# A change to a kernel

A Trainium2 kernel in raw Bass. Each change is traced through the code before it is run; then its result is given, and at the end why.

## The inputs

From the reference program:

~~~python
kernel_name = 'mk_xattn_ffn_d1_seqx_r4_51f25f'
~~~

The reference program's inputs, by name, type and shape:

~~~text
x: float32 [4, 512, 512]
itok_BxS_13_99985: int32 [4, 512]
ctx_2048: float32 [4, 512, 512]
L0_ffn_router_w: float32 [8, 512]
L0_ffn_wg: float32 [8, 512, 512]
L0_ffn_wu: float32 [8, 512, 512]
L0_ffn_wd: float32 [8, 512, 512]
~~~

## The kernel

This version passes the check below. Parts that the changes do not touch are left out, as marked.

~~~python
from contextlib import ExitStack
import concourse.bass as bass
from concourse import mybir
ALU = mybir.AluOpType
ACT = mybir.ActivationFunctionType
X = mybir.AxisListType.X
F32 = mybir.dt.float32
F32R = mybir.dt.float32r
BF16 = mybir.dt.bfloat16
F16 = mybir.dt.float16
I16 = mybir.dt.int16
I32 = mybir.dt.int32
U32 = mybir.dt.uint32
P = 128
N = 2048
D = 512
K = D // P
TILES = N // P
E1, E2 = 4, 8
B1 = TILES + E1 - 1
B2 = TILES + E2 - 1
MATS = 3 * E2
ID_STEP = 25000 // E1
EPS = 1e-5
QMAX = 127.0
MAGIC = 12582912.0
ROW = D + 4
SCALE_COL, OFFSET_COL, STEP_COL, CUBE_COL = range(D, D + 4)
LATE = 2
MADE = 10
DVE_COLS = 1024
RING = 4
WARM_UP1, WARM_UP2 = 20, 9
class At:
    def __init__(self, first, stride=0, turn=None):
        self.first, self.stride, self.turn = first, stride, turn
    def __add__(self, n):
        return At(self.first + n, self.stride, self.turn)
    def __sub__(self, n):
        return self + -n
    def __mul__(self, n):
        return At(self.first * n, self.stride * n, self.turn)
    def __floordiv__(self, n):
        assert self.stride % n == 0
        return At(self.first // n, self.stride // n, self.turn)
    def __mod__(self, n):
        assert self.stride % n == 0
        return self.first % n
    def __ge__(self, n):
        return self.first >= n
    @property
    def v(self):
        return self.first if self.turn is None else self.turn * self.stride + self.first
    def within(self, low, high, turns=1):
        if self.turn is not None:
            assert low <= self.first, (low, self.first)
            return True
        return low <= self.first < high
def run_ticks(eng, first, last, loop_first, unroll, turns, tick):
    for t in range(first, loop_first):
        tick(At(t))
    with eng.Fori(0, turns) as turn:
        for u in range(unroll):
            tick(At(loop_first + u, unroll, turn))
    for t in range(loop_first + unroll * turns, last + 1):
        tick(At(t))
T1_FIRST, T1_LAST, T1_LOOP, T1_UNROLL, T1_TURNS = -2, B1 + 2, 5, 4, 3
T2_FIRST, T2_LAST, T2_LOOP, T2_UNROLL, T2_TURNS = -2, B2 + 3, 4, 4, 4
assert T1_LOOP + T1_UNROLL * T1_TURNS + 1 <= B1
assert T2_LOOP + T2_UNROLL * T2_TURNS + 2 <= B2
def moe_program(nc, x_in, tokens_in, ctx_in, router_in, weights_in, out):
    with ExitStack() as whole:
        stack = [whole]
        def sb(name, shape, dt):
            return stack[-1].enter_context(nc.sbuf_tensor(name, shape, dt))
        def sem(name):
            return whole.enter_context(nc.semaphore(name))
        x1_rows = nc.dram_tensor("x1_rows", [N, ROW], F32).ap()
        bank = [whole.enter_context(nc.psum_tensor(f"bank{i}", [P, D], F32)) for i in range(8)]
        ternary = sb("ternary", [P, MATS * K * D], BF16)
        ident = sb("ident", [P, P], F32)
        before = sb("before", [P, P], F32)
        ones = sb("ones", [P, P], F32)
        iota_i = sb("iota_i", [P, P], I32)
        iota = sb("iota", [P, P], F32)
        iota16 = sb("iota16", [P, P], F16)
        half_powers = sb("half_powers", [P, 2], F32)
        token1 = sb("token1", [P, TILES], F32)
        token1_i = sb("token1_i", [P, TILES], I32)
        token_ids = sb("token_ids", [P, TILES], I32)
        at_least = sb("at_least", [P, (E1 + 1) * TILES], F32)
        member1 = sb("member1", [P, E1 * TILES], F32)
        member2 = sb("member2", [P, E2 * B1], F32)
        scan = sb("scan", [P, E2 * B2], F32)
        earlier = sb("earlier", [P, E2 * B1], F32)
        placed = sb("placed", [P, E2 * B2], F32)
        place = sb("place", [P, B1], F32)
        place_block = sb("place_block", [P, B1], F32)
        place_row = sb("place_row", [P, B1], F32)
        small = sb("small", [P, 10, E2], F32)
        table1 = sb("table1", [P, B1], F32)
        valid1 = sb("valid1", [P, B1], F32)
        choice = sb("choice", [P, B1], F32)
        pad = sb("pad", [P, B2], F32)
        gather1 = sb("gather1", [P, B1], I32)
        store1 = sb("store1", [P, B1], I32)
        gather2 = sb("gather2", [P, B2], I32)
        store2 = sb("store2", [P, B2], I32)
# ... lines 109 to 126 left out
        def sort_vector(dve, link, member, n_exp, n_tiles, n_blocks, tokens, experts, gather, store, hots, lap,
                        meanwhile, before_rows):
            width = n_exp * n_tiles
            m = member[:, 0:width]
            m3 = m.rearrange("p (e t) -> p e t", e=n_exp)
            blocks, blocks_sum, excess, excess_sum, start, lift, part = (small[:, i, 0:n_exp] for i in range(7))
            count_ps = bank[7][:, 256:256 + n_exp]
            dve.tensor_reduce(part, m3, X, ALU.add)
            link(dve.tensor_tensor_scan(scan[:, 0:width], ones_wide[:, 0:width], m, 0.0, ALU.mult, ALU.add))
            link(dve.tensor_tensor(earlier[:, 0:width], scan[:, 0:width], m, ALU.subtract))
            dve.sem_inc(sorting, 1)
            meanwhile()
            dve.wait_ge(sort_pe, 2 * lap + 1)
            link(dve.tensor_scalar(blocks, count_ps, 1.0 / P, 0.5 - 0.5 / P, ALU.mult, ALU.add))
            link(dve.tensor_scalar(blocks, blocks, MAGIC, MAGIC, ALU.add, ALU.subtract))
            link(dve.scalar_tensor_tensor(excess, blocks, float(P), count_ps, ALU.mult, ALU.subtract))
            dve.tensor_tensor_scan(blocks_sum, ones[:, 0:n_exp], blocks, 0.0, ALU.mult, ALU.add)
            link(dve.tensor_tensor_scan(excess_sum, ones[:, 0:n_exp], excess, 0.0, ALU.mult, ALU.add))
            dve.tensor_tensor(start, blocks_sum, blocks, ALU.subtract)
            link(dve.tensor_tensor(lift, excess_sum, excess, ALU.subtract))
            wide = [P, n_exp, n_tiles]
            rank3 = bank[7][:, 0:width].rearrange("p (e t) -> p e t", e=n_exp)
            placed3 = placed[:, 0:width].rearrange("p (e t) -> p e t", e=n_exp)
            link(dve.tensor_tensor(placed3, rank3, small[:, 5, 0:n_exp, None].to_broadcast(wide), ALU.add))
            link(dve.tensor_tensor(placed3, placed3, m3, ALU.mult))
            link(dve.tensor_reduce(place[:, 0:n_tiles], placed[:, 0:width].rearrange("p (e t) -> p t e", e=n_exp),
                                   X, ALU.add))
            link(dve.tensor_scalar(place_block[:, 0:n_tiles], place[:, 0:n_tiles], 1.0 / P, 0.5 / P - 0.5,
                                   ALU.mult, ALU.add))
            link(dve.tensor_scalar(place_block[:, 0:n_tiles], place_block[:, 0:n_tiles], MAGIC, MAGIC,
                                   ALU.add, ALU.subtract))
            dve.scalar_tensor_tensor(place_row[:, 0:n_tiles], place_block[:, 0:n_tiles], -float(P),
                                     place[:, 0:n_tiles], ALU.mult, ALU.add).then_inc(placing, 1)
            row_hot, block_hot = hots
            wide = [P, n_tiles, n_blocks]
            link(dve.tensor_tensor(block_hot[:, :, 0:n_blocks], iota[:, None, 0:n_blocks].to_broadcast(wide),
                                   place_block[:, 0:n_tiles, None].to_broadcast(wide), ALU.is_equal))
            dve.tensor_tensor(block_hot[:, :, 0:n_blocks], block_hot[:, :, 0:n_blocks],
                              tokens[:, 0:n_tiles, None].to_broadcast(wide), ALU.mult)
            before_rows()
            dve.wait_ge(placing, lap + 1)
            for t in range(pool_tiles(n_tiles), n_tiles):
                dve.tensor_scalar(row_hot[:, t, :], iota16[:, :], place_row[:, t:t + 1], None, ALU.is_equal)\
                    .then_inc(hot_ready, 1)
            table_ps = bank[6][:, 0:n_blocks]
            dve.wait_ge(sort_pe, 2 * lap + 2)
            link(dve.tensor_scalar(pad[:, 0:n_blocks], table_ps, 0.0, None, ALU.is_equal))
            link(dve.scalar_tensor_tensor(gather[:, 0:n_blocks], table_ps, -1.0, pad[:, 0:n_blocks],
                                          ALU.add, ALU.add))
            dve.sem_inc(sorted_sem[lap], 1)
            wide = [P, n_blocks, n_exp - 1]
            started = scan[:, 0:n_blocks * (n_exp - 1)].rearrange("p (b e) -> p b e", b=n_blocks)
            link(dve.tensor_tensor(started, iota[:, 0:n_blocks, None].to_broadcast(wide),
                                   small[:, 4:5, 1:n_exp].to_broadcast(wide), ALU.is_ge))
            link(dve.tensor_reduce(expert_f[:, 0:n_blocks], started, X, ALU.add))
            link(dve.tensor_copy(experts[:, 0:n_blocks], expert_f[:, 0:n_blocks]))
            dve.sem_inc(experts_ready, 1)
            link(dve.scalar_tensor_tensor(pad[:, 0:n_blocks], pad[:, 0:n_blocks], float(2 * N), table_ps,
                                          ALU.mult, ALU.add))
            link(dve.tensor_scalar(store[:, 0:n_blocks], pad[:, 0:n_blocks], -1.0, None, ALU.add))
        def pool_tiles(n_tiles):
            return n_tiles * 2 // 7
        def sort_pool(pool, n_tiles, hots, lap):
            pool.wait_ge(placing, lap + 1)
            for t in range(pool_tiles(n_tiles)):
                pool.tensor_scalar(hots[0][:, t, :], iota16[:, :], place_row[:, t:t + 1], None, ALU.is_equal)\
                    .then_inc(pool_hot_ready, 1)
        def warm_up(pe, n):
            for _ in range(n):
                pe.matmul(bank[3][:, :], iota16[:, :], iota16[:, None, :].to_broadcast([P, K, P]), start=True, stop=True)
        def sort_tensor(pe, member, n_exp, n_tiles, n_blocks, hots, tiles_before, lap, meanwhile):
            width = n_exp * n_tiles
            pe.wait_ge(sorting, lap + 1)
            pe.matmul(bank[7][:, 0:width], before[:, :], member[:, 0:width], start=True, stop=False)
            pe.matmul(bank[7][:, 0:width], ones[:, 0:P], earlier[:, 0:width], start=False, stop=True)
            pe.matmul(bank[7][:, 256:256 + n_exp], ones[:, 0:P], small[:, 6, 0:n_exp], start=True,
                      stop=True).then_inc(sort_pe, 1)
            meanwhile()
            row_hot, block_hot = hots
            n_pool = pool_tiles(n_tiles)
            for i in range(n_tiles - n_pool):
                pe.wait_ge(hot_ready, tiles_before - pool_tiles(tiles_before) + i + 1)
                last = pe.matmul(bank[6][:, 0:n_blocks], row_hot[:, n_pool + i, :], block_hot[:, n_pool + i, 0:n_blocks],
                                 start=(i == 0), stop=(i >= n_pool and i == n_tiles - n_pool - 1))
                if i < n_pool:
                    pe.wait_ge(pool_hot_ready, pool_tiles(tiles_before) + i + 1)
                    last = pe.matmul(bank[6][:, 0:n_blocks], row_hot[:, i, :], block_hot[:, i, 0:n_blocks],
                                     start=False, stop=(i == n_tiles - n_pool - 1))
            last.then_inc(sort_pe, 1)
        ones_wide = sb("ones_wide", [P, E2 * B1], F32)
        staged = [sb(f"staged{i}", [P, K * D], F32) for i in range(2)]
# ... lines 218 to 220 left out
        abs_ready, mean_ready, tern, tern_act = (sem(n) for n in ("abs_ready", "mean_ready", "tern", "tern_act"))
        mean_ps = bank[6]
        def step_inverse(dve, b):
            dve.wait_ge(step_ready, (b * 2 + 2).v)
            dve.reciprocal(ln2[b % 2][:, 8:9], row[b % 2][:, STEP_COL:STEP_COL + 1]).then_inc(step_inv, 1)
        def mean_of(dve, m):
            one = bass.ds(m.v, 1)
            dve.wait_ge(mean_ready, (m + 1).v)
            dve.tensor_scalar(w_mean[:, one], mean_ps[:, bass.ds((m + 64).v, 1)], 1.0 / (D * D), EPS,
                              ALU.mult, ALU.max).then_inc(tern, 1)
        def scale_of(dve, m):
            one = bass.ds(m.v, 1)
            dve.wait_ge(tern, (m * 4 + 1).v)
            dve.reciprocal(w_scale[:, one], w_mean[:, one]).then_inc(tern, 1)
        def scale_part(dve, m):
            one = bass.ds(m.v, 1)
            dve.wait_ge(tern, (m * 4 + 2).v)
            dve.tensor_scalar(ternary[:, bass.ds((m * (K * D)).v, DVE_COLS)].bitcast(I16),
                              staged[m % 2][:, 0:DVE_COLS], w_scale[:, one], None,
                              ALU.mult).then_inc(tern, 1)
        def sum_abs(m):
            nc.scalar.wait_ge(staged_in[m % 2], ((m // 2) * 16 + 16).v)
            nc.scalar.activation(ternary[:, bass.ds((m * (K * D)).v, K * D)], staged[m % 2][:, :], ACT.Abs,
                                 accum_out=abs_sum[:, bass.ds(m.v, 1)]).then_inc(abs_ready, 1)
        def sum_mean(pe, m):
            pe.wait_ge(abs_ready, (m + 1).v)
            if m >= 1:
                pe.wait_ge(tern, (m * 4 - 3).v)
            else:
                pe.wait_ge(table_read, 1)
            pe.matmul(mean_ps[:, bass.ds((m + 64).v, 1)], ones[:, 0:P], abs_sum[:, bass.ds(m.v, 1)],
                      start=True, stop=True).then_inc(mean_ready, 1)
        def cut(dve, m, scaled):
            cols = bass.ds((m * (K * D)).v, K * D)
            dve.wait_ge(tern, scaled.v)
            dve.wait_ge(tern_act, (m + 1).v)
            dve.tensor_scalar(ternary[:, cols], ternary[:, cols].bitcast(I16), 1.0, -1.0,
                              ALU.min, ALU.max).then_inc(tern, 1)
        block = whole.enter_context(nc.Block())
        with ExitStack() as inner:
# ... lines 261 to 282 left out
            def spare(matrix, n, dt):
                first = matrix * K * D
                return ternary[:, first:first + n].bitcast(dt)
# ... lines 286 to 301 left out
            router_sum_ready, router_mean_ready, centred = (
                sem(n) for n in ("router_sum_ready", "router_mean_ready", "centred"))
            hT_ps, pT_ps, x1T_ps, y_ps = bank[0], bank[1], bank[2], bank[3]
            a_ps = [bank[4], bank[5]]
            logits_ps = bank[7]
            @block.sync
            def _(sp):
# ... lines 309 to 312 left out
                def load(m):
                    if m >= 2:
                        sp.wait_ge(tern, (m * 4 - 5).v)
                        sp.wait_ge(tern_act, (m - 1).v)
                    sp.dma_start(staged[m % 2][:, :], weights_in[bass.ds(m.v, 1)].rearrange("a p n -> (a p) n"))\
                      .then_inc(staged_in[m % 2], 16)
# ... lines 319 to 326 left out
            def _(pool):
# ... lines 328 to 331 left out
                pool.memset(before[:, :], 0.0).then_inc(made, 1)
                pool.memset(ident[:, :], 0.0).then_inc(made, 1)
                pool.memset(half_powers[:, 0:1], -0.5).then_inc(made, 1)
                pool.memset(half_powers[:, 1:2], 0.5).then_inc(made, 1)
                pool.wait_ge(made, 8)
                pool.affine_select(before[:, :], before[:, :], [[-1, P]], ALU.is_ge, 1.0, base=0,
                                   channel_multiplier=1).then_inc(made, 1)
                pool.affine_select(ident[:, :], ident[:, :], [[-1, P]], ALU.not_equal, 1.0, base=0,
                                   channel_multiplier=1).then_inc(made, 1)
                def gather(b):
                    if b >= RING:
                        pool.wait_ge(x1_ready, (b - (RING - 1)).v)
                        pool.sem_inc(pool_passed, 1)
                    pool.tensor_copy(gather_at[b % RING][:, :], gather1[:, bass.ds(b.v, 1)])\
                        .then_inc(gather_at_ready, 1)
                    pool.wait_ge(gather_at_ready, (b + 1).v)
                    pool.sem_inc(pool_passed, 1)
                    pool.indirect_dma_start(x[b % RING][:, :], None, x_in,
                                            bass.IndirectOffsetOnAxis(ap=gather_at[b % RING][:, :], axis=0),
                                            bounds_check=N - 1, oob_is_err=False)\
                        .then_inc(x_in_sem[b % RING], 16)
                def tick(t):
                    b = t + 1
                    if b.within(0, B1):
# ... lines 356 to 359 left out
                        pool.sem_inc(pool_passed, 1)
                        pool.tensor_scalar(s[:, 0:1], mv1[b % 2][:, 1:2], EPS, None, ALU.add).then_inc(norm1, 1)
                        pool.wait_ge(norm1, (b * 3 + 1).v)
                        pool.sem_inc(pool_passed, 1)
# ... lines 364 to 408 left out
                    if b.within(0, B1):
                        s = ln2[b % 2]
                        pool.wait_ge(squares_ready, (b + 1).v)
                        pool.sem_inc(pool_passed, 1)
                        pool.tensor_scalar(s[:, 3:4], s[:, 2:3], 1.0 / D, EPS, ALU.mult, ALU.add).then_inc(norm2, 1)
                        pool.wait_ge(norm2, (b * 2 + 1).v)
                        pool.wait_ge(largest_ready, (b + 1).v)
# ... lines 416 to 430 left out
            def _(act):
                act.preload_act_table(ACT.Silu)
                for e in range(E1):
                    act.wait_ge(ctx_in_sem[e], 16)
                    nc.scalar.activation(ctx_hi[:, e * K * D:(e + 1) * K * D], ctx_raw[e], ACT.Copy)\
                        .then_inc(ctx_hi_ready, 1)
                def scale_part(m):
                    act.wait_ge(tern, (m * 4 + 2).v)
                    nc.scalar.activation(
                        ternary[:, bass.ds((m * (K * D) + DVE_COLS).v, K * D - DVE_COLS)].bitcast(I16),
                        staged[m % 2][:, DVE_COLS:], ACT.Copy, scale=w_scale[:, bass.ds(m.v, 1)])\
                        .then_inc(tern_act, 1)
                def tick(t):
                    b = t - 1
                    if b.within(0, B1):
                        act.wait_ge(pT_ready, (b + 1).v)
                        nc.scalar.activation(pT_hi[:, :], pT_ps[:, :], ACT.Copy).then_inc(pT_hi_ready, 1)
                    b = t - 2
                    if b.within(0, B1):
# ... lines 450 to 452 left out
                        s = ln2[b % 2]
                        nc.scalar.activation(squares[:, :], row[b % 2][:, 0:D], ACT.Square, bias=s[:, 1:2],
                                             accum_out=s[:, 2:3]).then_inc(squares_ready, 1)
                    b = t + 1
                    if b.within(0, B1):
# ... lines 458 to 460 left out
                        s = ln1[b % 2]
                        nc.scalar.activation(h[:, :], x[b % RING][:, :], ACT.Identity, bias=s[:, 2:3],
                                             scale=s[:, 1:2]).then_inc(h_ready, 1)
                    b = t
# ... lines 465 to 470 left out
                    if b.within(0, B1):
                        act.wait_ge(x1T_ready, (b + 1).v)
                        if b >= 1:
                            act.wait_ge(logits_ready, b.v)
                        nc.scalar.activation(x1T[:, :], x1T_ps[:, :], ACT.Copy).then_inc(x1T_copied, 1)
                    b = t + 1
                    if b.within(0, B1):
                        act.wait_ge(hT_ready, (b + 1).v)
                        if b >= 1:
                            act.wait_ge(a_ready, b.v)
                        nc.scalar.activation(hT_hi[:, :], hT_ps[:, :], ACT.Copy).then_inc(hT_hi_ready, 1)
                    m = t
                    if m.within(0, MATS - LATE):
                        scale_part(m)
                    m = t + 1
                    if m.within(0, MATS):
                        sum_abs(m)
                run_ticks(act, T1_FIRST, T1_LAST, T1_LOOP, T1_UNROLL, T1_TURNS, tick)
            @block.vector
            def _(dve):
                chain = sem("chain1")
                count = [0]
                def link(ins):
                    count[0] += 1
                    ins.then_inc(chain, 1)
                    dve.wait_ge(chain, count[0])
                dve.wait_ge(made, MADE)
                dve.wait_ge(inputs_in, 32)
                dve.tensor_copy(iota[:, :], iota_i[:, :])
                dve.tensor_copy(iota16[:, :], iota_i[:, :])
                link(dve.tensor_copy(token1[:, :], token1_i[:, :]))
                dve.memset(at_least[:, 0:TILES], 1.0)
                dve.memset(at_least[:, E1 * TILES:], 0.0)
                for e in range(1, E1):
                    last = dve.tensor_scalar(at_least[:, e * TILES:(e + 1) * TILES], token_ids[:, :],
                                             float(e * ID_STEP), None, ALU.is_ge)
                link(last)
                link(dve.tensor_tensor(member1[:, :], at_least[:, 0:E1 * TILES], at_least[:, TILES:], ALU.subtract))
                def centre_router():
                    router3 = router[:, :].rearrange("p (k e) -> p k e", k=K)
                    dve.wait_ge(router_mean_ready, 1)
                    link(dve.tensor_scalar(router_sum[:, :], logits_ps[:, 0:E2], 1.0 / D, None, ALU.mult))
                    dve.tensor_tensor(router3, router3, router_sum[:, None, :].to_broadcast([P, K, E2]),
                                      ALU.subtract).then_inc(centred, 1)
                dve.tensor_reduce(router_sum[:, :], router[:, :].rearrange("p (k e) -> p e k", k=K), X,
                                  ALU.add).then_inc(router_sum_ready, 1)
                sort_vector(dve, link, member1, E1, TILES, B1, token1, expert1, gather1, store1, hots1, 0,
                            centre_router, lambda: None)
                link(dve.tensor_copy(table1[:, :], bank[6][:, 0:B1]))
                dve.sem_inc(table_read, 1)
                link(dve.tensor_scalar(valid1[:, :], table1[:, :], 0.0, None, ALU.is_gt))
                def low_halves(e):
                    cols = slice(e * K * D, (e + 1) * K * D)
                    dve.wait_ge(ctx_hi_ready, e + 1)
                    dve.tensor_tensor(ctx_lo[:, cols], ctx_raw[e], ctx_hi[:, cols].bitcast(F32),
                                      ALU.subtract).then_inc(ctx_lo_ready, 1)
                def tick(t):
                    b = t - 2
                    if b.within(0, B1):
# ... lines 530 to 532 left out
                        dve.scalar_tensor_tensor(row[b % 2][:, 0:D], y_ps[:, :], 1.0, x[b % RING][:, :], ALU.mult,
                                                 ALU.add, accum_out=ln2[b % 2][:, 0:1]).then_inc(x1_ready, 1)
                    b = t - 3
                    if b.within(0, B1):
# ... lines 537 to 558 left out
                    if b.within(0, B1):
                        dve.wait_ge(pT_hi_ready, (b + 1).v)
                        if b >= 1:
                            dve.wait_ge(y_ready, b.v)
                        dve.tensor_tensor(pT_lo[:, :], pT_ps[:, :], pT_hi[:, :].bitcast(F32), ALU.subtract)\
                            .then_inc(pT_lo_ready, 1)
                    b = t - 2
# ... lines 566 to 581 left out
                    if b.within(0, B1):
                        dve.wait_ge(hT_hi_ready, (b + 1).v)
                        dve.tensor_tensor(hT_lo[:, :], hT_ps[:, :], hT_hi[:, :].bitcast(F32), ALU.subtract)\
                            .then_inc(hT_lo_ready, 1)
                    b = t + 2
# ... lines 587 to 610 left out
            def _(pe):
# ... lines 612 to 616 left out
                sort_tensor(pe, member1, E1, TILES, B1, hots1, 0, 0, lambda: None)
                def transpose(ps, src):
                    for k in range(K):
                        last = pe.transpose(ps[:, k * P:(k + 1) * P], src[:, k * P:(k + 1) * P], ident[:, :])
                    return last
                def expert_of(b):
                    return pe.value_load(expert1[0:1, bass.ds(b.v, 1)], min_val=0, max_val=E1 - 1)
                def product(ps, hi, lo, e):
                    pairs = [(hi, ctx_hi), (hi, ctx_lo), (lo, ctx_hi)]
                    for n, (left, right) in enumerate(pairs):
                        for k in range(K):
                            last = pe.matmul(ps[:, :], left[:, k * P:(k + 1) * P],
                                             right[:, bass.ds(e * (K * D) + k * D, D)],
                                             start=(n == 0 and k == 0), stop=(n == 2 and k == K - 1))
                    return last
                def tick(t):
                    b = t - 1
# ... lines 634 to 663 left out
                    if b.within(0, B1):
                        e = expert_of(b)
                        pe.wait_ge(pT_lo_ready, (b + 1).v)
                        if b >= 1:
                            pe.wait_ge(x1_ready, b.v)
                        product(y_ps, pT_hi, pT_lo, e).then_inc(y_ready, 1)
                    b = t - 2
                    if b.within(0, B1):
                        pe.wait_ge(x1T_copied, (b + 1).v)
                        if b >= 1:
                            pe.wait_ge(routed, (b * 2).v)
                        for k in range(K):
                            last = pe.matmul(logits_ps[:, 0:E2], x1T[:, k * P:(k + 1) * P],
                                             router[:, k * E2:(k + 1) * E2], start=(k == 0), stop=(k == K - 1))
                        last.then_inc(logits_ready, 1)
                pe.wait_ge(experts_ready, 1)
                tick(At(T1_FIRST))
                warm_up(pe, WARM_UP1)
                run_ticks(pe, T1_FIRST + 1, T1_LAST, T1_LOOP, T1_UNROLL, T1_TURNS, tick)
            stack.pop()
        with ExitStack() as inner:
            stack.append(inner)
            row_hot2 = sb("row_hot2", [P, B1, P], F16)
            block_hot2 = sb("block_hot2", [P, B1, B2], F16)
            hots2 = (row_hot2, block_hot2)
            x1 = sb("x1_slots", [P, B2 * ROW], F32)
            t8 = [sb(f"t8_{i}", [P, D], F32) for i in range(2)]
            qT = [sb(f"qT{i}", [P, D], BF16) for i in range(2)]
            relu = sb("relu", [P, D], F32)
            relu2 = sb("relu2", [P, D], F32)
            prod = [sb(f"prod{i}", [P, D], F32) for i in range(2)]
            r8 = sb("r8", [P, D], F32)
            rT = [sb(f"rT{i}", [P, D], BF16) for i in range(2)]
            fac = [sb(f"fac{i}", [P, 6], F32) for i in range(2)]
            magic = sb("magic", [P, 1], F32)
            gu_mean = sb("gu_mean", [P, E2], F32)
            gu_block = sb("gu_block", [P, B2], F32)
            d_block = sb("d_block", [P, B2], F32)
            out_scale = sb("out_scale", [P, B2], F32)
            d_mean = sb("d_mean", [P, E2], F32)
            x1_in = [sem(f"x1_in{i}") for i in range(2)]
            t8_ready, tT_ready, qT_ready = (sem(n) for n in ("t8_ready", "tT_ready", "qT_ready"))
            g_ready, u_ready, relu_ready, relu2_ready = (sem(n) for n in ("g_ready", "u_ready", "relu_ready", "relu2_ready"))
            size_ready, amax_ready = sem("size_ready"), sem("amax_ready")
            prod_ready, factors, r8_ready, rT_ps_ready, rT_ready = (
                sem(n) for n in ("prod_ready", "factors", "r8_ready", "rT_ps_ready", "rT_ready"))
            d_ready, out_ready, out_done = sem("d_ready"), sem("out_ready"), sem("out_done")
            g_ps, u_ps = [bank[0], bank[1]], [bank[2], bank[3]]
            tT_ps = [bank[4], bank[7]]
            rT_ps, d_ps = bank[5], bank[6]
            def row_of(b, first, n):
                return x1[:, bass.ds((b * ROW + first).v, n)]
            @block.gpsimd
            def _(pool):
                sort_pool(pool, B1, hots2, 1)
                for i in range(2):
                    pool.wait_ge(row_out[i], 16 * ((B1 - i + 1) // 2))
                pool.wait_ge(sorted2, 1)
                for b in range(B2):
                    if b >= 2:
                        pool.wait_ge(x1_in[b % 2], 16 * (b // 2))
                    pool.indirect_dma_start(x1[:, b * ROW:(b + 1) * ROW], None, x1_rows,
                                            bass.IndirectOffsetOnAxis(ap=gather2[:, b:b + 1], axis=0),
                                            bounds_check=N - 1, oob_is_err=False).then_inc(x1_in[b % 2], 16)
                for b in range(B2):
                    pool.wait_ge(out_ready, b + 1)
                    pool.indirect_dma_start(out, bass.IndirectOffsetOnAxis(ap=store2[:, b:b + 1], axis=0),
                                            x1[:, b * ROW:b * ROW + D], None,
                                            bounds_check=N - 1, oob_is_err=False).then_inc(out_done, 16)
                pool.wait_ge(out_done, 16 * B2)
            @block.scalar
            def _(act):
                def late_part(i):
                    m = MATS - LATE + i
                    act.wait_ge(late, 2 * i + 2)
                    nc.scalar.activation(ternary[:, m * K * D:(m + 1) * K * D].bitcast(I16), staged[m % 2][:, :],
                                         ACT.Copy, scale=w_scale[:, m:m + 1]).then_inc(tern_act, 1)
                late_part(0)
                sum_abs(At(MATS - 1))
                late_part(1)
                def tick(t):
                    b = t + 2
                    if b.within(0, B2):
                        act.wait_ge(x1_in[b % 2], ((b // 2) * 16 + 16).v)
                        if b >= 2:
                            act.wait_ge(tT_ready, (b - 1).v)
                        nc.scalar.activation(t8[b % 2][:, :], row_of(b, 0, D), ACT.Identity,
                                             bias=row_of(b, OFFSET_COL, 1),
                                             scale=row_of(b, SCALE_COL, 1)).then_inc(t8_ready, 1)
                    b = t
                    if b.within(0, B2):
                        act.wait_ge(g_ready, (b + 1).v)
                        if b >= 1:
                            act.wait_ge(relu2_ready, b.v)
                        nc.scalar.activation(relu[:, :], g_ps[b % 2][:, :], ACT.Relu).then_inc(relu_ready, 1)
                        act.wait_ge(relu_ready, (b + 1).v)
                        if b >= 1:
                            act.wait_ge(prod_ready, b.v)
                        nc.scalar.activation(relu2[:, :], relu[:, :], ACT.Square).then_inc(relu2_ready, 1)
                    b = t - 2
                    if b.within(0, B2):
                        act.wait_ge(rT_ps_ready, (b + 1).v)
                        if b >= 2:
                            act.wait_ge(d_ready, (b - 1).v)
                        nc.scalar.activation(rT[b % 2][:, :], rT_ps[:, :], ACT.Copy, bias=-MAGIC)\
                            .then_inc(rT_ready, 1)
                    b = t - 1
                    if b.within(0, B2):
                        act.wait_ge(factors, (b * 4 + 4).v)
                        if b >= 1:
                            act.wait_ge(rT_ps_ready, b.v)
                        nc.scalar.activation(r8[:, :], prod[b % 2][:, :], ACT.Identity, bias=magic[:, :],
                                             scale=fac[b % 2][:, 3:4]).then_inc(r8_ready, 1)
                run_ticks(act, T2_FIRST, T2_LAST, T2_LOOP, T2_UNROLL, T2_TURNS, tick)
            @block.vector
            def _(dve):
                chain = sem("chain2")
                count = [0]
                def link(ins):
                    count[0] += 1
                    ins.then_inc(chain, 1)
                    dve.wait_ge(chain, count[0])
                dve.wait_ge(chosen, B1)
                member3 = member2[:, :].rearrange("p (e t) -> p e t", e=E2)
                wide = [P, E2, B1]
                link(dve.tensor_tensor(member3, iota[:, 0:E2, None].to_broadcast(wide),
                                       choice[:, None, :].to_broadcast(wide), ALU.is_equal))
                link(dve.tensor_tensor(member3, member3, valid1[:, None, :].to_broadcast(wide), ALU.mult))
                means = w_mean[:, :].rearrange("p (e k) -> p k e", k=3)
                def last_steps():
                    step_inverse(dve, At(B1 - 1))
                    m = At(MATS - LATE - 1)
                    mean_of(dve, m)
                    scale_of(dve, m)
                    scale_part(dve, m)
                def late_scale(i):
                    one = slice(MATS - LATE + i, MATS - LATE + i + 1)
                    dve.wait_ge(mean_ready, MATS - LATE + i + 1)
                    dve.tensor_scalar(w_mean[:, one], bank[5][:, i:i + 1], 1.0 / (D * D), EPS, ALU.mult, ALU.max)\
                        .then_inc(late, 1)
                    dve.wait_ge(late, 2 * i + 1)
                    dve.reciprocal(w_scale[:, one], w_mean[:, one]).then_inc(late, 1)
                sort_vector(dve, link, member2, E2, B1, B2, table1, expert2, gather2, store2, hots2, 1,
                            last_steps, lambda: late_scale(0))
                late_scale(1)
                dve.memset(magic[:, :], MAGIC)
                link(dve.tensor_tensor(gu_mean[:, :], means[:, 0, :], means[:, 0, :], ALU.mult))
                dve.wait_ge(late, 4)
                dve.tensor_scalar(d_mean[:, :], means[:, 2, :], 1.0 / (QMAX * QMAX), None, ALU.mult)
                link(dve.scalar_tensor_tensor(gu_mean[:, :], gu_mean[:, :], QMAX, means[:, 1, :],
                                              ALU.mult, ALU.mult))
                cut(dve, At(MATS - LATE - 1), At(4 * (MATS - LATE) - 1))
                def late_cut(i):
                    m = MATS - LATE + i
                    dve.wait_ge(tern_act, m + 1)
                    cols = slice(m * K * D, (m + 1) * K * D)
                    dve.tensor_scalar(ternary[:, cols], ternary[:, cols].bitcast(I16), 1.0, -1.0,
                                      ALU.min, ALU.max).then_inc(late, 1)
                late_cut(0)
                wide = [P, B2, E2]
                is_expert = scan[:, 0:B2 * E2].rearrange("p (b e) -> p b e", b=B2)
                picked = placed[:, 0:B2 * E2].rearrange("p (b e) -> p b e", b=B2)
                link(dve.tensor_tensor(is_expert, iota[:, None, 0:E2].to_broadcast(wide),
                                       expert_f[:, 0:B2, None].to_broadcast(wide), ALU.is_equal))
                for mean, by_block in ((gu_mean, gu_block), (d_mean, d_block)):
                    link(dve.tensor_tensor(picked, is_expert, mean[:, None, :].to_broadcast(wide), ALU.mult))
                    link(dve.tensor_reduce(by_block[:, :], picked, X, ALU.add))
                late_cut(1)
                def tick(t):
                    b = t - 1
                    if b.within(0, B2):
                        dve.wait_ge(prod_ready, (b + 1).v)
                        dve.tensor_reduce(fac[b % 2][:, 0:1], prod[b % 2][:, :], X, ALU.max,
                                          apply_absolute_value=True).then_inc(amax_ready, 1)
                    b = t - 4
                    if b.within(0, B2):
                        dve.wait_ge(d_ready, (b + 1).v)
                        dve.wait_ge(factors, (b * 4 + 4).v)
                        dve.scalar_tensor_tensor(row_of(b, 0, D), d_ps[:, :], out_scale[:, bass.ds(b.v, 1)], row_of(b, 0, D),
                                                 ALU.mult, ALU.add).then_inc(out_ready, 1)
                    b = t - 1
                    if b.within(0, B2):
                        f = fac[b % 2]
                        dve.wait_ge(amax_ready, (b + 1).v)
                        dve.wait_ge(size_ready, (b + 1).v)
                        dve.tensor_scalar(f[:, 2:3], f[:, 0:1], f[:, 1:2], QMAX * EPS, ALU.mult, ALU.max)\
                            .then_inc(factors, 1)
                    b = t
                    if b.within(0, B2):
                        dve.tensor_scalar(fac[b % 2][:, 1:2], row_of(b, CUBE_COL, 1), gu_block[:, bass.ds(b.v, 1)], None,
                                          ALU.mult).then_inc(size_ready, 1)
                    b = t - 1
                    if b.within(0, B2):
                        f = fac[b % 2]
                        dve.wait_ge(factors, (b * 4 + 1).v)
                        dve.reciprocal(f[:, 4:5], f[:, 2:3]).then_inc(factors, 1)
                        dve.tensor_scalar(out_scale[:, bass.ds(b.v, 1)], f[:, 2:3], d_block[:, bass.ds(b.v, 1)], None,
                                          ALU.mult).then_inc(factors, 1)
                        dve.wait_ge(factors, (b * 4 + 2).v)
                        dve.tensor_scalar(f[:, 3:4], f[:, 1:2], f[:, 4:5], QMAX, ALU.mult, ALU.mult)\
                            .then_inc(factors, 1)
                    b = t + 1
                    if b.within(0, B2):
                        dve.wait_ge(tT_ready, (b + 1).v)
                        if b >= 2:
                            dve.wait_ge(u_ready, (b - 1).v)
                        dve.tensor_scalar(qT[b % 2][:, :], tT_ps[b % 2][:, :], MAGIC, MAGIC, ALU.add, ALU.subtract)\
                            .then_inc(qT_ready, 1)
                    b = t
                    if b.within(0, B2):
                        dve.wait_ge(u_ready, (b + 1).v)
                        dve.wait_ge(relu2_ready, (b + 1).v)
                        if b >= 2:
                            dve.wait_ge(r8_ready, (b - 1).v)
                        dve.tensor_tensor(prod[b % 2][:, :], u_ps[b % 2][:, :], relu2[:, :], ALU.mult)\
                            .then_inc(prod_ready, 1)
                run_ticks(dve, T2_FIRST, T2_LAST, T2_LOOP, T2_UNROLL, T2_TURNS, tick)
            @block.tensor
            def _(pe):
                def late_mean(i):
                    m = MATS - LATE + i
                    pe.wait_ge(abs_ready, m + 1)
                    if i >= 1:
                        pe.wait_ge(late, 2 * i)
                    pe.matmul(bank[5][:, i:i + 1], ones[:, 0:P], abs_sum[:, m:m + 1], start=True,
                              stop=True).then_inc(mean_ready, 1)
                sort_tensor(pe, member2, E2, B1, B2, hots2, TILES, 1,
                            lambda: late_mean(0))
                late_mean(1)
                def transpose(ps, src):
                    for k in range(K):
                        last = pe.transpose(ps[:, k * P:(k + 1) * P], src[:, k * P:(k + 1) * P], ident[:, :])
                    return last
                def product(ps, left, e, kind):
                    for k in range(K):
                        last = pe.matmul(ps[:, :], left[:, k * P:(k + 1) * P],
                                         ternary[:, bass.ds(e * (3 * K * D) + (kind * K + k) * D, D)],
                                         start=(k == 0), stop=(k == K - 1))
                    return last
                def expert_of(b):
                    return pe.value_load(expert2[0:1, bass.ds(b.v, 1)], min_val=0, max_val=E2 - 1)
                def tick(t):
                    e, e_down = (expert_of(b) if b.within(0, B2) else None for b in (t, t - 3))
                    b = t + 1
                    if b.within(0, B2):
                        pe.wait_ge(t8_ready, (b + 1).v)
                        if b >= 2:
                            pe.wait_ge(qT_ready, (b - 1).v)
                        transpose(tT_ps[b % 2], t8[b % 2]).then_inc(tT_ready, 1)
                    b = t
                    if b.within(0, B2):
                        pe.wait_ge(qT_ready, (b + 1).v)
                        if b >= 2:
                            pe.wait_ge(prod_ready, (b - 1).v)
                        if b.turn is None and b.first == 0:
                            pe.wait_ge(tern, 4 * (MATS - LATE))
                            pe.wait_ge(late, 3 * LATE)
                        product(g_ps[b % 2], qT[b % 2], e, 0).then_inc(g_ready, 1)
                        product(u_ps[b % 2], qT[b % 2], e, 1).then_inc(u_ready, 1)
                    b = t - 2
                    if b.within(0, B2):
                        pe.wait_ge(r8_ready, (b + 1).v)
                        if b >= 1:
                            pe.wait_ge(rT_ready, b.v)
                        transpose(rT_ps, r8).then_inc(rT_ps_ready, 1)
                    b = t - 3
                    if b.within(0, B2):
                        pe.wait_ge(rT_ready, (b + 1).v)
                        if b >= 1:
                            pe.wait_ge(out_ready, b.v)
                        product(d_ps, rT[b % 2], e_down, 2).then_inc(d_ready, 1)
                pe.wait_ge(experts_ready, 2)
                warm_up(pe, WARM_UP2)
                run_ticks(pe, T2_FIRST, T2_LAST, T2_LOOP, T2_UNROLL, T2_TURNS, tick)
            stack.pop()
def kernel(x, itok_BxS_13_99985, ctx_2048, L0_ffn_router_w, L0_ffn_wg, L0_ffn_wu, L0_ffn_wd):
# ... lines 940 to 942 left out
    def chunked(w):
        n = w.shape[0]
        w = w.transpose(0, 2, 1).reshape(n, K, P, w.shape[1])
        return np.ascontiguousarray(w.transpose(0, 2, 1, 3).reshape(n, P, -1))
# ... lines 947 to 955 left out
    args = [nc.dram_tensor(name, a.shape, mybir.dt.from_np(a.dtype), kind="ExternalInput").ap()
            for name, a in arrays.items()]
    out = nc.dram_tensor("out_rows", (N, D), F32, kind="ExternalOutput").ap()
# ... lines 959 to 962 left out
~~~

## The check

Each version is built for the chip and then run in the instruction-level simulator with its race detector on. The run must end, and the outputs must be finite and agree with the reference within bounds. A version can fail by a data race, a semaphore race, a deadlock, NaN or inf, wrong values, a read of memory that it has not written, or a refusal by the build. The simulator fills memory that was never written with NaN and refuses most reads of bytes that still belong to an earlier tile.

## Change 1, to the kernel above

~~~diff
--- before.py
+++ after.py
@@ -687,15 +687,15 @@
             block_hot2 = sb("block_hot2", [P, B1, B2], F16)
             hots2 = (row_hot2, block_hot2)
             x1 = sb("x1_slots", [P, B2 * ROW], F32)
-            t8 = [sb(f"t8_{i}", [P, D], F32) for i in range(2)]
+            t8 = [sb(f"t8_{i}", [P, D], I16) for i in range(2)]
             qT = [sb(f"qT{i}", [P, D], BF16) for i in range(2)]
             relu = sb("relu", [P, D], F32)
             relu2 = sb("relu2", [P, D], F32)
             prod = [sb(f"prod{i}", [P, D], F32) for i in range(2)]
-            r8 = sb("r8", [P, D], F32)
+            r8 = sb("r8", [P, D], I16)
             rT = [sb(f"rT{i}", [P, D], BF16) for i in range(2)]
             fac = [sb(f"fac{i}", [P, 6], F32) for i in range(2)]
-            magic = sb("magic", [P, 1], F32)
+            ident16 = sb("ident16", [P, P], BF16)
             gu_mean = sb("gu_mean", [P, E2], F32)
             gu_block = sb("gu_block", [P, B2], F32)
             d_block = sb("d_block", [P, B2], F32)
@@ -709,8 +709,8 @@
                 sem(n) for n in ("prod_ready", "factors", "r8_ready", "rT_ps_ready", "rT_ready"))
             d_ready, out_ready, out_done = sem("d_ready"), sem("out_ready"), sem("out_done")
             g_ps, u_ps = [bank[0], bank[1]], [bank[2], bank[3]]
-            tT_ps = [bank[4], bank[7]]
-            rT_ps, d_ps = bank[5], bank[6]
+            tT_ps = [bank[i][:, 0:D // 2].bitcast(BF16) for i in (4, 7)]
+            rT_ps, d_ps = bank[5][:, 0:D // 2].bitcast(BF16), bank[6]
             def row_of(b, first, n):
                 return x1[:, bass.ds((b * ROW + first).v, n)]
             @block.gpsimd
@@ -765,14 +765,14 @@
                         act.wait_ge(rT_ps_ready, (b + 1).v)
                         if b >= 2:
                             act.wait_ge(d_ready, (b - 1).v)
-                        nc.scalar.activation(rT[b % 2][:, :], rT_ps[:, :], ACT.Copy, bias=-MAGIC)\
+                        nc.scalar.activation(rT[b % 2][:, :], bank[5][:, 0:D // 2].bitcast(I16), ACT.Copy)\
                             .then_inc(rT_ready, 1)
                     b = t - 1
                     if b.within(0, B2):
                         act.wait_ge(factors, (b * 4 + 4).v)
                         if b >= 1:
                             act.wait_ge(rT_ps_ready, b.v)
-                        nc.scalar.activation(r8[:, :], prod[b % 2][:, :], ACT.Identity, bias=magic[:, :],
+                        nc.scalar.activation(r8[:, :], prod[b % 2][:, :], ACT.Copy,
                                              scale=fac[b % 2][:, 3:4]).then_inc(r8_ready, 1)
                 run_ticks(act, T2_FIRST, T2_LAST, T2_LOOP, T2_UNROLL, T2_TURNS, tick)
             @block.vector
@@ -806,7 +806,7 @@
                 sort_vector(dve, link, member2, E2, B1, B2, table1, expert2, gather2, store2, hots2, 1,
                             last_steps, lambda: late_scale(0))
                 late_scale(1)
-                dve.memset(magic[:, :], MAGIC)
+                dve.tensor_copy(ident16[:, :], ident[:, :])
                 link(dve.tensor_tensor(gu_mean[:, :], means[:, 0, :], means[:, 0, :], ALU.mult))
                 dve.wait_ge(late, 4)
                 dve.tensor_scalar(d_mean[:, :], means[:, 2, :], 1.0 / (QMAX * QMAX), None, ALU.mult)
@@ -867,8 +867,7 @@
                         dve.wait_ge(tT_ready, (b + 1).v)
                         if b >= 2:
                             dve.wait_ge(u_ready, (b - 1).v)
-                        dve.tensor_scalar(qT[b % 2][:, :], tT_ps[b % 2][:, :], MAGIC, MAGIC, ALU.add, ALU.subtract)\
-                            .then_inc(qT_ready, 1)
+                        dve.tensor_copy(qT[b % 2][:, :], tT_ps[b % 2].bitcast(I16)).then_inc(qT_ready, 1)
                     b = t
                     if b.within(0, B2):
                         dve.wait_ge(u_ready, (b + 1).v)
@@ -892,7 +891,8 @@
                 late_mean(1)
                 def transpose(ps, src):
                     for k in range(K):
-                        last = pe.transpose(ps[:, k * P:(k + 1) * P], src[:, k * P:(k + 1) * P], ident[:, :])
+                        last = pe.transpose(ps[:, k * P:(k + 1) * P], src[:, k * P:(k + 1) * P].bitcast(BF16),
+                                            ident16[:, :])
                     return last
                 def product(ps, left, e, kind):
                     for k in range(K):
~~~

### Trace

1. Hunks in order.
 - Hunk 1: `t8` (two slots) and `r8` go from F32 to I16, still [P, 512]. `magic` [P, 1] is removed. `ident16` [P, 128] BF16 is new.
 - Hunk 2: `tT_ps` becomes the first 256 fp32 columns of banks 4 and 7 seen as 512 BF16. `rT_ps` is the same view of bank 5.
 - Hunk 3: ACT reads bank 5 as I16 with plain Copy, and writes `r8` with Copy and a scale.
 - Hunk 4: `dve.tensor_copy(ident16, ident)` replaces the memset of `magic`.
 - Hunk 5: `qT` is a copy from `tT_ps` seen as I16, in place of add and subtract of MAGIC.
 - Hunk 6: `pe.transpose` takes `src` bitcast to BF16 and `ident16`.

2. Shapes and space. 256 fp32 columns are 1024 bytes, which hold 512 BF16; slices k*128..(k+1)*128 are 256 bytes each, all within one 2 KiB bank. SBUF: the two `t8` slots fall from 4096 to 2048 bytes and `r8` from 2048 to 1024, while `ident16` adds 256. The total shrinks.

3. Are the 2-byte PSUM writes legal? The Trainium skill's PSUM page states that transposes write the input dtype uncast, and that 2-byte transposes write paired slots in one 4-byte word; with unit step and an aligned even run every element lands at its own address. Here each slice starts at a multiple of 256 bytes with 128 elements. The output, the source view and the identity are all BF16. VectorE and ScalarE only read these narrow views, at 2-byte multiples, and `qT` and `rT` go to SBUF. Legal on the printed operands.

4. Does rounding survive? Formerly MAGIC rounded after the transpose; now the write to I16 rounds. The passing code already converts scaled weights to I16 in `scale_part` and then clamps them to -1..1, so a rounding conversion is what it relies on. The exact quantization range comes from `SCALE_COL` and `OFFSET_COL`, whose writers are left out. No failure follows from the printed lines.

5. Do bit patterns pass the PE? A value of -1 is 0xFFFF, a NaN as BF16; 1 is 0x0001, a subnormal. If the transpose moves elements, the bits survive; if it multiplies by the identity, they do not. The skill's wording "write the input dtype uncast" favours movement, but does not state that NaN payloads survive. Open risk, kept for the end.

6. Removed names. `magic` was read only by the `r8` activation, which now has no bias. The `rT` activation drops `bias=-MAGIC`, consistent with `r8` no longer carrying MAGIC. The `qT` copy keeps its waits on `tT_ready` and `u_ready` and its increment of `qT_ready`. No wait left with a removed block.

7. New name `ident16`: who writes it, and what orders that before the first read? The write is the unlinked `dve.tensor_copy(ident16[:, :], ident[:, :])`, just after `late_scale(1)`. Its source `ident` was made by the pool and waited for by the vector stream at `dve.wait_ge(made, MADE)` in the first phase.

8. The first reader. PE in phase two runs `sort_tensor`, `late_mean(1)`, `pe.wait_ge(experts_ready, 2)`, `warm_up`, then ticks from -2. At t=-2, b=t+1=-1 is outside the range. At t=-1, b=0: `pe.wait_ge(t8_ready, 1)`, no `qT_ready` wait since b<2, then `transpose(tT_ps[0], t8[0])`, whose four instructions read `ident16`.

9. Does `experts_ready` order the copy? Its second increment is `dve.sem_inc(experts_ready, 1)` inside `sort_vector` with lap 1, before that function returns. The copy comes after the return and after `late_scale(1)`. So `experts_ready` at 2 says nothing about `ident16`.

10. Does `late_mean` order it? `late_mean(1)` waits `late` >= 2, met by `late_scale(0)`, which runs as `before_rows` inside `sort_vector`. It also precedes the copy. The `sort_pe` and `hot_ready` handshakes are all inside the sort too.

11. Does `t8_ready` order it through ACT? ACT runs `late_part(0)` (`late` >= 2), `sum_abs(At(MATS - 1))`, `late_part(1)` (`late` >= 4), then at t=-2, b=0 waits on `x1_in[0]` >= 16 and writes `t8[0]`. The fourth `late` increment is attached to the reciprocal in `late_scale(1)`, the instruction directly in front of the copy. The chain therefore reaches up to the reciprocal and stops one instruction short.

12. Does the gather chain help? `x1_in` comes from the pool, which waited `sorted2`; its line of definition is left out, but `sorted_sem[lap]` is incremented inside `sort_vector`, before the copy. The other pool waits are on `row_out` and its own DMAs. No edge from the copy.

13. Later edges. Product b=0 waits `qT_ready` >= 1 and `late` >= 6. By then the vector stream has passed `link` calls and `late_cut(1)`, so reads from there are better placed. The transpose for b=1 is issued at t=0, ahead of that product in the tick, again with only `t8_ready`. So both first transposes read `ident16` without any semaphore chain from its write.

14. Could timing hide this? After `late` reaches 4, ACT still does a 2048-element activation and a 512-element one before `t8_ready`, whereas the copy covers 128 elements. The value is therefore likely present when PE reads. Likely timing is no ordering, however, and the check runs with a race detector. The old code did not have this exposure: PE used `ident`, finished in phase one, and ACT's read of `magic` stood behind `factors`, signalled from vector ticks after many linked instructions.

15. Remaining places. Bank 5: `late_mean` outputs are read by `late_scale` long before rT at t=2. Bank 7: the sort's reads of it by DVE precede `late_scale(1)`, and `tT_ps[1]` follows `t8_ready`, hence `late` >= 4, as before. `r8` reuse keeps `rT_ps_ready`; `t8` reuse keeps `tT_ready`.

16. Weighing. The missing edge between DVE's write of `ident16` and PE's first transpose is independent of schedule and is met at the first phase-two transpose. The NaN bit patterns of step 5 could only appear in that same transpose's data, and are uncertain. The forecast is a data race on `ident16`.

Verdict before the run: it fails with a data race (chance of passing: 8 in 100).

### Result

The version failed with a data race.

~~~text
RaceCondition: Single-core race (core 0)
READ(ident16) without proper synchronization with prior op WRITE(ident16) which is DVE instruction #398, but this READ is only synchronized with DVE instructions through #397.
Prior Instruction I-4131 : DVE TensorCopy out=[dt.bfloat16@ident16_set:[[128, 128], [1, 128]]] in=[dt.float32@ident_set:[[128, 128], [1, 128]]] 
Current Instruction I-4589 :  PE Matmult wait:S[t8_ready]>=1 out=[dt.bfloat16@bank4_set:[[1024, 128], [1, 128]]] in=[dt.bfloat16@ident16_set:[[128, 128], [1, 128]], dt.bfloat16@t8_0_set:[[512, 128], [1, 128]]] start_tensor_calc=True stop_tensor_calc=True is_transpose=True tile_size=(128, 128) tile_position=(0, 0) 
~~~

## Trying a fix

Step 11 found this fault: PE I-4589 gets through `t8_ready` only as far as DVE #397, the reciprocal in `late_scale(1)`, while the write of `ident16` is #398. The copy must complete before that reciprocal raises `late`, so that the existing chain covers it.

~~~diff
--- before.py
+++ after.py
@@ -806,6 +806,6 @@
                 sort_vector(dve, link, member2, E2, B1, B2, table1, expert2, gather2, store2, hots2, 1,
                             last_steps, lambda: late_scale(0))
+                link(dve.tensor_copy(ident16[:, :], ident[:, :]))
                 late_scale(1)
-                dve.tensor_copy(ident16[:, :], ident[:, :])
                 link(dve.tensor_tensor(gu_mean[:, :], means[:, 0, :], means[:, 0, :], ALU.mult))
                 dve.wait_ge(late, 4)
~~~

The linked copy completes before the fourth increment of `late`; ACT waits for that count before it writes `t8`, and PE waits on `t8_ready`. No count on `late` changes, and `link` counts its own extra increment. The earlier write could meet an old user of the reused bytes, but `chosen` and `mean_ready` likely cover those. The larger risk is the integer patterns passing the transpose, which the race hid; `is_transpose=True` favours a pass. Chance of passing: 85 in 100.

The patched version passed the check.

The pass confirms that the first transposes no longer race with the copy, and that the integer patterns come through; the patched version was not run on a chip. The patch cures the fault. It is not the only cure: with the copy left in its old place, a PE wait on an increment raised by a later vector instruction, such as the one in `late_cut(0)`, would also serve. `link` was not tested apart from the move. "`chosen` and `mean_ready` likely cover those" guesses at left-out lines.

## Why change 1 failed

With no drain or barrier between them, a read on one engine of what another engine's instruction wrote needs a chain of waits back to an increment that the write, or a later compute instruction in the writer's stream, raises on completion; the message says only that proper synchronization with the prior write is missing. Before the change, PE transposed with `ident`, made in the first phase, and ACT's read of `magic` stood behind the wait on `factors`, which vector instructions after the write of `magic` raise.

On a chip the engines are unsynchronized, so the hazard is real. ACT's 2048-element pass in `late_part(1)` makes a stale read unlikely, and nothing forbids one; not run.

The trace in hindsight. Steps 9 to 11 decided it, and they hold.

Step 4 is false for `r8`: its old activation added MAGIC as the bias, so that rounding came before the transpose, and `rT` took MAGIC off after it; only `qT` rounded after its transpose. The range of `r8` comes from `fac`, not from `SCALE_COL` and `OFFSET_COL`. Step 12 leaves out two pool waits: `placing`, raised inside `sort_vector`, and `out_ready`, waited on only after the gathers; neither orders the copy before the first transpose. Step 16 is too narrow, since negative I16 values can also pass through later `t8` transposes and those of `r8`. None of this touches the verdict.

Step 5's doubt about NaN patterns is settled for the simulator, since the patched version keeps the same bitcast transposes and passes. The rounding of step 4 passes there too; its range argument for `t8` rests on left-out writers of `SCALE_COL` and `OFFSET_COL`.

To carry over. When a constant tile is replaced by a new one that another engine reads, with no barrier between, follow each wait before its first read back to the exact increment and check that the write itself or a later compute instruction in the writer's stream raises it on completion, or that the writer's engine raises it behind its own wait or drain for the write. An increment on the instruction just before the write orders nothing about it.
